# A change to a kernel

A Trainium2 kernel in Tile. Each change is traced through the code before it is run; then its result is given, and at the end why.

## The inputs

From the reference program:

~~~python
kernel_name = 'mk_hybrid_d1_jaxref_r4_37da21'
~~~

The reference program's inputs, by name, type and shape:

~~~text
L0_attn_a_x: float32 [2, 2048, 256]
L0_attn_a_Wqkv: float32 [256, 192]
L0_attn_a_Wout: float32 [64, 256]
L0_attn_a_bout: float32 [256]
L0_attn_b_Wq: float32 [256, 256]
L0_attn_b_bq: float32 [256]
L0_attn_b_Wk: float32 [256, 256]
L0_attn_b_bk: float32 [256]
L0_attn_b_Wv: float32 [256, 256]
L0_attn_b_bv: float32 [256]
L0_attn_b_Wo: float32 [256, 256]
L0_attn_b_bo: float32 [256]
L0_ffn_ln_gamma: float32 [256]
L0_ffn_ln_beta: float32 [256]
L0_ffn_abel_w: float32 [256, 256]
L0_ffn_abel_b: float32 [256]
L0_ffn_moe_gate_w: float32 [256, 8]
L0_ffn_moe_gate_b: float32 [8]
L0_ffn_ew1: float32 [8, 256, 512]
L0_ffn_eb1: float32 [8, 512]
L0_ffn_ew2: float32 [8, 512, 256]
L0_ffn_eb2: float32 [8, 256]
L0_ffn_gens: float32 [3, 256, 256]
L0_ffn_gc_w: float32 [512, 1]
L0_ffn_gc_b: float32 [1]
~~~

## The kernel

This version passes the check below. Parts that the changes do not touch are left out, as marked.

~~~python
import math
from contextlib import ExitStack
import numpy as np
import concourse.bass as bass
import concourse.tile as tile
from concourse import mybir
from concourse.bass import ds
from concourse.masks import make_identity, make_causal_mask, make_upper_triangular
F32 = mybir.dt.float32
F16 = mybir.dt.float16
BF16 = mybir.dt.bfloat16
I32 = mybir.dt.int32
U32 = mybir.dt.uint32
AF = mybir.ActivationFunctionType
ALU = mybir.AluOpType
AX = mybir.AxisListType
PSUM = bass.MemoryType.PSUM
DRAM = bass.MemoryType.DRAM
PE = mybir.EngineType.PE
P = 128
NB = 2
SEQ = 2048
NT = SEQ // P
C = 256
NE = 8
HID = 512
NJ = 2 * NT + NE - 1
C1 = C + 1
ND = C + NE
# ... lines 30 to 36 stand in the diff
SIG = 2.0 ** -(9 + LNXS)
LNP = 14 * math.log(2.0)
MAGIC = 0x5F3759DF
class Op:
    __slots__ = ("eng", "fn", "cost", "xfer", "idx", "group", "succs", "need", "est", "done", "set")
# ... lines 42 to 48 stand in the diff
        self.free = dict.fromkeys(self.ENGS, 0.0)
        self.dma = self.hw = 0.0
        self.group = self.set = None
# ... lines 52 to 62 left out
        ps, pn = dims[0]
# ... lines 64 to 96 left out
    def add(self, eng, fn, outs, ins, cost, xfer=0.0, group=None, const=(), tables=None):
        if self.direct:
            return fn()
        o = Op()
        o.eng, o.fn, o.cost, o.xfer, o.group, o.set = eng, fn, cost, xfer, group, tables
        o.idx, o.succs, o.est, o.done = self.n, [], 0.0, False
        self.n += 1
        preds = set()
        rins = [self.region(a) for a in ins]
        routs = [self.region(a) for a in outs]
        for r in rins + [self.region(a) for a in const]:
            for q, w in self.writes.get(r[0], ()):
                if self.meet(r, q):
                    preds.add(w)
        for r in routs:
            ws, rs = self.writes.setdefault(r[0], []), self.reads.setdefault(r[0], [])
            for rec in (ws, rs):
                keep = []
                for q, w in rec:
                    if self.meet(r, q) and not (rec is ws and group is not None and group == w.group):
                        preds.add(w)
                        if group is None and self.covers(r, q):
                            continue
                    keep.append((q, w))
                rec[:] = keep
        for r in rins:
            self.reads.setdefault(r[0], []).append((r, o))
        for r in routs:
            self.writes[r[0]].append((r, o))
        o.need = 0
        for w in preds:
            if not w.done:
                w.succs.append(o)
                o.need += 1
            else:
                o.est = max(o.est, w.est)
        self.ops.append(o)
        return o
    def flush(self, until=None):
        free = self.free
# ... lines 137 to 142 left out
        stop = None
        while left:
            best = None
# ... lines 146 to 151 stand in the diff
            if stop is not None and t >= stop:
                break
            o = min(
                (o for o in ready[e] if o.est <= t + self.SLACK),
# ... lines 156 to 162 stand in the diff
                self.set = o.set
            free[e] = t + cost
            if o.xfer:
                if e in ("SP", "ACT"):
# ... lines 167 to 185 left out
        out.sort(key=lambda x: x[:2])
        for t, _, o in out:
# ... lines 188 to 201 left out
class Eng:
    def __init__(self, order, name, engine):
        self.o, self.n, self.e = order, name, engine
    def __getattr__(self, m):
        f = getattr(self.e, m)
        def call(*a, **k):
            pos = [x for x in a if isinstance(x, bass.AP)]
            named = [x for n, x in k.items() if isinstance(x, bass.AP) and n not in ("out", "accum_out")]
            if k.get("out") is not None:
                outs, ins = [k["out"]], pos + named
            else:
                outs, ins = [pos[0]], pos[1:] + named
# ... lines 214 to 228 left out
        ps = any(x.space == PSUM for x in outs + ins)
# ... lines 230 to 247 left out
class Ring:
    def __init__(self, alloc, bufs=1):
        self.alloc, self.n, self.bufs, self.at = alloc, bufs, {}, {}
    def tile(self, shape, dt, tag=None, name=None, bufs=None):
        tag = tag or name
        n = 1
        for k in shape[1:]:
            n *= k
        w = n * mybir.dt.size(dt) // 4 if n * mybir.dt.size(dt) % 4 == 0 else n * mybir.dt.size(dt) // 4 + 1
        if tag not in self.bufs:
            self.bufs[tag] = [self.alloc(max(w, 8), f"{tag}_{i}") for i in range(bufs or self.n)]
            self.at[tag] = 0
        b = self.bufs[tag]
        a = b[self.at[tag] % len(b)]
        self.at[tag] += 1
        if dt != F32:
            a = a.bitcast(dt)
        a = a[: shape[0], :n]
        if len(shape) > 2:
            names = "abcd"[: len(shape) - 1]
            a = a.rearrange(f"p ({' '.join(names)}) -> p {' '.join(names)}", **dict(zip(names, shape[1:])))
        return a
def build(tc, I, out, stop=None):
# ... lines 271 to 274 left out
def _build(ctx, tc, I, out, stop):
# ... lines 276 to 278 left out
    cp = pool("const", 1)
    pp = pool("psum", 1, space=PSUM)
    dp = pool("dram", 1, space=DRAM)
    pad = cp.tile([P, 8], F32, name="pad")
    order = Order(lambda: nc.gpsimd.memset(pad[:, 0:1], 0.0))
    build.order = order
    V, S, G, T, Q = (
# ... lines 286 to 288 left out
    def fresh(w, name):
        return cp.tile([P, w], F32, name=name)
    AR = cp.tile([P, ARENA], F32, name="AR")
    ends = {"prep": 0, "work": 0}
    def cut(which):
        def alloc(w, name):
            w = (w + 7) // 8 * 8
            a = AR[:, ends[which] : ends[which] + w]
            ends[which] += w
# ... lines 298 to 304 stand in the diff
        if tag not in banks:
            banks[tag] = [[pp.tile([P, 512], F32, name=f"{tag}{i}") for i in range(bufs)], 0]
        b = banks[tag]
        b[1] += 1
        return b[0][b[1] % bufs]
    def bS():
        return bank("S", 4)
    def bX():
        return bank("X", 2)
    def bO():
        return bank("O", 2)
    def bc(ap, axis, n):
        a = ap.unsqueeze(axis)
        s = list(a.shape)
        s[axis] = n
        return a.to_broadcast(s)
    def const(tile, fn, cost):
        order.add("POOL", fn, [tile], [], cost)
# ... lines 323 to 343 left out
    for e in range(NE):
        G.memset(iota8[:, e : e + 1], float(e))
        if e:
            G.memset(tri8[:, e, 0:e], 1.0)
    iotaj_i = cp.tile([1, NJ], I32, name="iotaj_i")
# ... lines 349 to 354 stand in the diff
        V.tensor_scalar(ti, u.bitcast(I32), 1, None, ALU.logical_shift_right)
        V.tensor_scalar(y.bitcast(I32), ti, -1, MAGIC, ALU.mult, ALU.add)
        for _ in range(3):
# ... lines 358 to 365 stand in the diff
            T.transpose(ps[0:1, j * P : (j + 1) * P], cols[:, j : j + 1], ident)
        mx = sm.tile([1, k], F32, tag="mx", name="mx")
        V.tensor_reduce(mx, ps[0:1, : k * P].rearrange("o (k p) -> o k p", k=k), AX.X, ALU.max)
        return mx
    def fields(mx, k):
        e = sm.tile([1, k], I32, tag="ex", name="ex")
        V.tensor_scalar(e, mx.bitcast(I32), 23, None, ALU.logical_shift_right)
        V.tensor_scalar(e, e, 40, None, ALU.max)
        return e
    def exponents(cols, k):
        return fields(maxima(cols, k), k)
    def powers(dst, fields, k):
        b = sm.tile([1, k], I32, tag="pw", name="pw")
        V.tensor_scalar(b, fields, 23, None, ALU.logical_shift_left)
        ps = bX()
        T.matmul(ps[:, :k], onesr, b.bitcast(F32), start=True, stop=True)
        V.tensor_copy(dst, ps[:, :k])
# ... lines 383 to 389 left out
        S.activation(hi, src, AF.Copy, scale=scale)
        V.scalar_tensor_tensor(lo, src, scale, hi, ALU.mult, ALU.subtract)
    def mm3(ps, lhs, rhs, first=True, last=True):
        seq = [(0, 0), (0, 1), (1, 0)]
        n = 0
        for k in range(2):
            for a, b in seq:
                T.matmul(ps, lhs(a, k), rhs(b, k), start=first and n == 0, stop=last and n == 5)
                n += 1
# ... lines 399 to 407 stand in the diff
            mv[b] = sm.tile([P, NT, 2], F32, tag=f"mv{b}", name="mv", bufs=2)
        for t in ts:
            st = sm.tile([P, 6], F32, tag="st", name="st", bufs=3)
            V.bn_stats(st, X[b][:, t, :])
# ... lines 412 to 419 stand in the diff
        XT = big.tile([P, NT, 4, P], F16, tag="big", name="XT")
        yield XT
        for g0 in range(0, NT, grp):
            ts = range(g0, g0 + grp)
# ... lines 424 to 429 left out
            for h in range(g0, g0 + grp, 2):
                xr = lp.tile([P, 2, 2 * C], F16, tag="xr", name="xr", bufs=2)
# ... lines 432 to 450 left out
    b2r = cp.tile([P, C], BF16, name="b2r")
# ... lines 452 to 455 left out
    gcw = cp.tile([P, 2 * C], F32, name="gcw")
    hgcb = cp.tile([P, 1], F32, name="hgcb")
    sc_kv = cp.tile([P, 2], F32, name="sc_kv")
    sc_d = cp.tile([P, 2], F32, name="sc_d")
    sc_1 = cp.tile([P, 3], F32, name="sc_1")
    sc_2 = cp.tile([P, 3], F32, name="sc_2")
    sc_c = cp.tile([P, 5], F32, name="sc_c")
    def bcast_row(dst, row, q=None):
        (q or G).dma_start(dst, row.to_broadcast([P, row.shape[-1]]))
    def col2(dst, vec, q=None):
        (q or G).dma_start(dst, vec.rearrange("(k p) -> p k", p=P), allow_slow_non_contiguous=True)
    wkv = wp.tile([P, 2, 2, P], F16, name="wkv")
    wqT = wp.tile([64, C], F32, name="wqT")
    wout = wp.tile([64, C], F32, name="wout")
    bout = wp.tile([1, C], F32, name="bout")
    bdm = wp.tile([64, 64], F32, name="bdm")
    const(bdm, lambda: make_block_mask(nc, bdm), 700.0)
# ... lines 473 to 479 stand in the diff
    g255 = wp.tile([P, 1], F32, name="g255")
    col2(gam, I["ln_gamma"])
    col2(bet, I["ln_beta"])
# ... lines 483 to 494 stand in the diff
        scale_pair(sc_kv, mx)
        split(wkv[:, :, 0, :], wkv[:, :, 1, :], f, sc_kv[:, 0:1])
        w255 = wp.tile([64, 1], F32, tag="w255", name="w255")
        V.tensor_copy(w255, wqT[:, C - 1 : C])
        V.tensor_scalar(wqT, wqT, w255, None, ALU.subtract)
    def bias_row(dst, n, wf, b_row):
        ps = bX()
        for k in range(2):
            T.matmul(ps[0:1, :n], bet[:, k : k + 1], wf[:, k, :], start=k == 0, stop=k == 1)
        V.tensor_tensor(dst, ps[0:1, :n], b_row, ALU.add)
    def fold_gamma(wf, n, r):
        V.tensor_scalar(r, r, g255, None, ALU.mult)
        for k in range(2):
# ... lines 508 to 524 stand in the diff
        split(wd[:, :, 0, :], wd[:, :, 1, :], f, sc_d[:, 0:1])
# ... lines 526 to 555 stand in the diff
        V.tensor_scalar(f3[:, 1:2], e1, 14 + LNXS, None, ALU.subtract)
        V.tensor_scalar(f3[:, 2:3], e1, -1, 259, ALU.mult, ALU.add)
        powers(sc_1, f3, 3)
    def prep_w1(st):
        for e in range(NE):
            f = st[:, e % 4]
            Q.dma_start(f, I["ew1"][e].rearrange("(k p) c -> p k c", p=P))
# ... lines 563 to 572 stand in the diff
    s177 = math.sqrt(177.0)
    x1c = x3 * (1 + s177) / 88
    x2c = x3 * (1 + s177) / 352
    x4c = (-271 + 29 * s177) / (315 * x3)
    x5c = 11 * (-1 + s177) / (1260 * x3)
    x6c = 11 * (-9 + s177) / (5040 * x3)
    x7c = (89 - s177) / (5040 * x3 * x3)
    y2c = (857 - 58 * s177) / 630
    Y = [c2(2, C) for g in range(3)]
    YT = [c2(2, C) for g in range(3)]
    id2 = c1(2, C)
    Rx = wp.tile([P, 2, C], F32, name="Rx")
    def mm256(ps, lT, r, n=C):
# ... lines 586 to 592 left out
    def v2(ps):
        return ps.rearrange("p (k c) -> p k c", k=2)
    def squarings():
        for g in range(3):
            ps = bS()
            mm256(ps, YT[g], Y[g])
            V.scalar_tensor_tensor(Y[g], Y[g], 2.0, v2(ps), ALU.mult, ALU.add)
        for g in range(3):
            pt = bS()
            tr256(pt, Y[g])
# ... lines 603 to 658 stand in the diff
            tr256(pt, Y[g])
            S.copy(YT[g], v2(pt))
            yield
        for _ in range(SQ):
# ... lines 663 to 667 left out
        order.flush(until=ends_expm[0])
        order.direct = True
# ... lines 670 to 672 left out
        order.direct = False
    def product():
# ... lines 675 to 677 left out
        ps = bS()
        mm256(ps, YT[1], Y[2])
        V.tensor_copy(Y[1], v2(ps))
        ps = bS()
        mm256(ps, YT[0], Y[1])
        V.tensor_copy(Rx, v2(ps))
# ... lines 684 to 702 stand in the diff
        V.reciprocal(is2, sc_1[:, 2:3])
        V.tensor_tensor(sc_2[:, 1:2], sc_2[:, 1:2], is2, ALU.mult)
        V.tensor_tensor(sc_2[:, 2:3], sc_2[:, 2:3], sc_1[:, 2:3], ALU.mult)
        for e in range(NE):
            f = st[:, e % 4]
            Q.dma_start(f, I["ew2T"][e].rearrange("(k p) c -> p k c", p=P))
            for j in range(4):
                ps = bS()
                for k in range(2):
                    T.matmul(ps[:, :C], f[:, k, j * P : (j + 1) * P], Rx[:, k, :], start=k == 0, stop=k == 1)
# ... lines 713 to 719 stand in the diff
        bf = wp.tile([NE, C], F32, name="bf")
        V.tensor_scalar(bf, ps[:NE, :C], sc_2[:NE, 2:3], None, ALU.mult)
        b3 = wp.tile([NE, 3, C], BF16, name="b3")
        for k in range(3):
# ... lines 724 to 739 stand in the diff
                V.tensor_scalar(t[n][:, k, :], t[n][:, k, :], col[:, k, :], None, ALU.subtract)
            G.dma_start(t[n][:, :, C - 1], I[bn].rearrange("(k p) -> p k", p=P), allow_slow_non_contiguous=True)
        V.tensor_scalar(t["Wq"], t["Wq"], 1.0 / 16.0, None, ALU.mult)
        mm = wp.tile([P, 2], F32, name="mma")
        fg, fv = c1(2, C), c1(2, C)
        ps = bX()
        mm256(ps, t["Wq"], t["Wk"])
        V.tensor_copy(fg, v2(ps))
        ps = bX()
# ... lines 749 to 770 left out
    def a_ctx(b, XT):
        ct = bO()
        for g in range(4):
            ps = bX()
            p3 = ps.rearrange("p (t c) -> p t c", t=4)
# ... lines 776 to 778 left out
            ka = wp.tile([P, 4, 64], F32, tag="ka", name="ka", bufs=2)
            va = wp.tile([P, 4, 64], F32, tag="va", name="va", bufs=2)
            s1 = wp.tile([P, 4, 8], F32, tag="ks", name="ks", bufs=2)
            k4 = p3[:, :, 0:64].rearrange("p t (h d) -> p t h d", h=8)
# ... lines 783 to 789 stand in the diff
            V.tensor_tensor(ka4, ka4, bc(s1, 3, 8), ALU.mult)
            for k in range(4):
                t = 4 * g + k
                T.matmul(ct[:64, :64], va[:, k, :], ka[:, k, :], start=t == 0, stop=t == NT - 1)
# ... lines 794 to 796 left out
        ps = bX()
# ... lines 798 to 804 left out
        mx = sm.tile([P, 1], F32, tag="mxc", name="mxc")
# ... lines 806 to 812 left out
    def a_out(b, XT):
        gt, sc = gw[b]
        for t in range(NT):
            ps = bO()
# ... lines 817 to 855 stand in the diff
            u = sm.tile([P, 2, grp], F32, tag="fu", name="fu")
            r = sm.tile([P, 2, grp], F32, tag="fr", name="fr")
            V.tensor_scalar(u[:, 0, :], mv[b][:, g0 : g0 + grp, 1], EPS, None, ALU.add)
            V.scalar_tensor_tensor(u[:, 1, :], u[:, 0, :], EPS, mv[b][:, g0 : g0 + grp, 1], ALU.mult, ALU.add)
            rsqrt(r.rearrange("p a b -> p (a b)"), u.rearrange("p a b -> p (a b)"), 2 * grp)
            V.tensor_scalar(r1[:, g0 : g0 + grp], r[:, 0, :], 1.0, None, ALU.add)
            V.scalar_tensor_tensor(
                mr[:, g0 : g0 + grp], mv[b][:, g0 : g0 + grp, 0], -1.0, r[:, 0, :], ALU.mult, ALU.mult
            )
# ... lines 865 to 874 stand in the diff
                    ps = bX()
                    mm3(ps[:, :ND], lambda a, c: xt[:, k, 2 * a + c, :], lambda a, c: wd[:, c, a, :])
                    ab = lp.tile([P, C], F32, tag="ab", name="ab", bufs=2)
# ... lines 878 to 883 stand in the diff
        io = bc(iota8, 1, NT)
        m01 = rtile("m01", [P, 2, NT])
        ii = rtile("ii", [P, NT])
        tt = rtile("tt", [P, NT, NE])
        M = rtile("M", [P, 2, NT, NE])
        l2 = rtile("l2", [P, NT, NE])
        cur = lg
        for k in range(2):
# ... lines 892 to 895 left out
            V.tensor_tensor(M[:, k], io, bc(ii, 2, NE), ALU.is_equal)
            if k == 0:
                V.scalar_tensor_tensor(l2, M[:, 0], -3.0e38, lg, ALU.mult, ALU.add)
                cur = l2
# ... lines 900 to 912 stand in the diff
        T.matmul(pr, ltri, Mb, start=True, stop=False)
        for t in range(NT):
            T.matmul(pr[:, t + 1 :, :], ones16, bc(Mb[:, t, :], 1, NT - t), start=False, stop=t == NT - 1)
        ci = rtile("ci", [P, NE], I32)
        V.tensor_scalar(ci, pr[:, NT, :], 127.0, None, ALU.add)
        V.tensor_scalar(ci, ci, 7, None, ALU.logical_shift_right)
        nt = rtile("nt", [P, NE])
        V.tensor_copy(nt, ci)
        pre = rtile("pre", [P, NE, NE])
# ... lines 922 to 943 stand in the diff
                ei = rt.tile([1, NJ], I32, tag="ei", name="ei")
                V.tensor_scalar(ei, ej, float(NE - 1), None, ALU.min)
                s["ei"] = ei
            yield
    serial = [0]
# ... lines 949 to 954 stand in the diff
        xt, ex, hT, yd = {}, {}, {}, []
# ... lines 956 to 962 stand in the diff
            x = xt.pop(j)
            v = ex[j] = [None, f"expert{serial[0]}"]
            serial[0] += 1
# ... lines 966 to 986 left out
        def second(j):
            v, t = ex.pop(j), hT.pop(j)
            p2 = bO()
            for q in range(4):
                th, tl = t[:, 0, q, :], t[:, 1, q, :]
                dyn(
                    p2, lambda th=th: th, lambda q=q: w2x[:, q, ds(v[0] * HID, HID)], [w2r, th], v, HID,
                    start=q == 0, stop=False,
                )
                dyn(
                    p2[:, :C], lambda tl=tl: tl, lambda q=q: w2x[:, q, ds(v[0] * HID, C)], [w2r, tl], v, C,
                    start=False, stop=False,
# ... lines 999 to 1010 stand in the diff
                load(j + 2)
            if j >= DEEP:
                second(j - DEEP)
            if j < NJ:
                first(j)
            if len(yd) > 1:
                store()
# ... lines 1018 to 1045 stand in the diff
        for t in range(NT):
            ps = bO()
            mm3(ps[:, :C], lambda a, c: XT[:, t, 2 * a + c, :], lambda a, c: wv[:, c, a, :])
# ... lines 1049 to 1062 left out
        def scores(i):
# ... lines 1064 to 1084 left out
            l4 = sm.tile([P, 4], F32, tag="l4", name="l4")
            for q, (k, n) in enumerate(ch):
                w = n * P
# ... lines 1088 to 1094 stand in the diff
                pTs.append(pT)
            l = sm.tile([P, 1], F32, tag="l", name="l")
            V.tensor_reduce(l, l4[:, :nch], AX.X, ALU.add)
# ... lines 1098 to 1100 left out
        def values(i):
            ch, pTs, l = st.pop(i)
            po = bO()
            for q, (k, n) in enumerate(ch):
                pT = pTs[q]
                for s in range(n):
                    first, last = q == 0 and s == 0, q == len(ch) - 1 and s == n - 1
# ... lines 1108 to 1121 left out
        for _ in g:
# ... lines 1123 to 1177 left out
    def until(g, mark):
        for v in g:
            yield
            if v == mark:
# ... lines 1182 to 1187 stand in the diff
    weave(c1, f_pre(0, None, 4, 1))
    weave(f_pairs(0, wk), f_pre(1, None, 4, 1), 1, 1)
    weave(f_pairs(1, wk), f_comb(0, wk), 2, 1)
    run(f_comb(1, wk))
# ... lines 1192 to 1200 left out
def layout(inputs):
    a = {k: np.asarray(v) for k, v in inputs.items()}
    pa, pb, pf = "L0_attn_a_", "L0_attn_b_", "L0_ffn_"
# ... lines 1204 to 1227 left out
~~~

## The check

Each version is built for the chip and then run in the instruction-level simulator with its race detector on. The run must end, and the outputs must be finite and agree with the reference within bounds. A version can fail by a data race, a semaphore race, a deadlock, NaN or inf, wrong values, a read of memory that it has not written, or a refusal by the build. The simulator fills memory that was never written with NaN and refuses most reads of bytes that still belong to an earlier tile. Tile gives a tile its slot at its first write; tiles of one tag take their slots in the order in which the code first writes them, while other ready work may be reordered; a deadlock over slots is found when the kernel is built.

## Change 1, to the kernel above

~~~diff
--- before.py
+++ after.py
@@ -30,7 +30,8 @@
 LNXS = 10
 XS = float(2**LNXS)
 EPS = 1e-5
-SQ = 6
+SQ = 4
+W = 2 * C + 8
 DEEP = 3
 ARENA = 8192
 DEBUG = 1
@@ -42,7 +43,7 @@
 class Order:
     ENGS = ("PE", "ACT", "DVE", "POOL", "SP")
     LAT = {"PE": 200.0, "ACT": 145.0, "DVE": 140.0, "POOL": 120.0, "SP": 0.0}
-    DMA_LEAD, DMA_DONE, HWDGE, SLACK, TABLES = 1300.0, 1000.0, 500.0, 60.0, 1300.0
+    DMA_LEAD, DMA_DONE, HWDGE, SLACK, TABLES, AHEAD = 1300.0, 1000.0, 500.0, 60.0, 1300.0, 2500.0
     def __init__(self, spacer):
         self.ops, self.writes, self.reads, self.direct, self.spacer = [], {}, {}, False, spacer
         self.n = 0
@@ -146,6 +147,8 @@
             for e in self.ENGS:
                 if ready[e]:
                     t = max(free[e], min(o.est for o in ready[e]))
+                    if e == "SP":
+                        t = max(t, self.dma - self.AHEAD)
                     if best is None or t < best[0]:
                         best = (t, e)
             t, e = best
@@ -156,7 +159,7 @@
                 key=lambda o: (o.set is not None and self.set is not None and o.set != self.set, o.idx),
             )
             ready[e].remove(o)
-            t = max(free[e], o.est)
+            t = max(t, o.est)
             cost = o.cost
             if o.set is not None and o.set != self.set:
                 cost += self.TABLES
@@ -298,7 +301,8 @@
             assert ends[which] <= ARENA, (which, name, ends)
             return a
         return alloc
-    sm, lp, rt, big = Ring(fresh, 2), Ring(fresh, 2), Ring(fresh, 2), Ring(fresh, 3)
+    sm, lp, rt = Ring(fresh, 2), Ring(fresh, 2), Ring(fresh, 2)
+    big = Ring(lambda w, name: fresh(NT * (C + 2), name), 3)
     wp, wk = Ring(cut("prep")), Ring(cut("work"))
     banks = {}
     def bank(tag, bufs):
@@ -349,6 +353,16 @@
     G.iota(iotaj_i, pattern=[[1, NJ]], base=0, channel_multiplier=0)
     iotaj = cp.tile([1, NJ], F32, name="iotaj")
     V.tensor_copy(iotaj, iotaj_i)
+    idi = cp.tile([P, 2, NT], I32, name="idi")
+    G.iota(idi, pattern=[[1, 2], [2 * P, NT]], base=1, channel_multiplier=2)
+    offi = cp.tile([P, NJ], I32, name="offi")
+    G.iota(offi, pattern=[[P, NJ]], base=2 * SEQ + 1, channel_multiplier=1)
+    zid = cp.tile([P, 1, 2], F32, name="zid")
+    G.memset(zid, 0.0)
+    par = cp.tile([P, NT], F32, name="par")
+    p2 = par.rearrange("p (q a) -> p q a", a=2)
+    G.memset(p2[:, :, 0], 0.0)
+    G.memset(p2[:, :, 1], 1.0)
     def rsqrt(y, u, n):
         ti = sm.tile([P, n], I32, tag="nwi", name="nwi")
         ta = sm.tile([P, n], F32, tag="nwa", name="nwa")
@@ -358,8 +372,8 @@
             V.scalar_tensor_tensor(ta, u, -0.5, y, ALU.mult, ALU.mult)
             V.tensor_tensor(ta, ta, y, ALU.mult)
             V.scalar_tensor_tensor(y, ta, 1.5, y, ALU.add, ALU.mult)
-    def absmax(dst, src):
-        V.tensor_reduce(dst, src, AX.XY if len(src.shape) == 3 else AX.X, ALU.max, apply_absolute_value=True)
+    def absmax(dst, src, e=V):
+        e.tensor_reduce(dst, src, AX.XY if len(src.shape) == 3 else AX.X, ALU.max, apply_absolute_value=True)
     def maxima(cols, k):
         ps = bX()
         for j in range(k):
@@ -399,9 +413,12 @@
     X = [cp.tile([P, NT, C], F32, name=f"X{b}") for b in range(NB)]
     def load_x(b):
         for q in range(4):
-            (Q if q % 2 == 0 else S).dma_start(
+            Q.dma_start(
                 X[b][:, 4 * q : 4 * q + 4, :], I["x"][b, 512 * q : 512 * (q + 1)].rearrange("(t p) c -> p t c", p=P)
             )
+    for _ in range(3):
+        xn = lp.tile([P, C], F32, tag="xn", name="xn", bufs=3)
+        G.memset(xn[:, C - 1 : C], XS)
     mv = {}
     def stats(b, ts, key):
         if ts[0] == 0:
@@ -412,8 +429,7 @@
             V.bn_aggr(mv[b][:, t, :], st)
     def rows(xr, b, t, m, r):
         xn = lp.tile([P, C], F32, tag="xn", name="xn", bufs=3)
-        V.tensor_scalar(xn, X[b][:, t, :], m, r, ALU.subtract, ALU.mult)
-        V.memset(xn[:, C - 1 : C], XS)
+        V.tensor_scalar(xn[:, : C - 1], X[b][:, t, : C - 1], m, r, ALU.subtract, ALU.mult)
         S.copy(xr[:, :C], xn)
         G.tensor_tensor(xr[:, C:], xn, xr[:, :C], ALU.subtract)
     def ln_xt(b, grp):
@@ -473,7 +489,7 @@
     hot = wp.tile([1, P], F32, name="hot")
     G.memset(hot, 0.0)
     G.memset(hot[:, P - 1 : P], 1.0)
-    zt = wp.tile([P, 512], F16, name="zt")
+    zt = wp.tile([P, W], F16, name="zt")
     G.memset(zt, 0.0)
     gam = wp.tile([P, 2], F32, name="gam")
     bet = wp.tile([P, 2], F32, name="bet")
@@ -483,12 +499,12 @@
     G.dma_start(g255, I["ln_gamma"][C - 1 : C].unsqueeze(0).to_broadcast([P, 1]))
     def prep_kv():
         f = c1(2, P)
-        S.dma_start(f, I["Wqkv"][:, 64:192].rearrange("(k p) c -> p k c", p=P))
+        Q.dma_start(f, I["Wqkv"][:, 64:192].rearrange("(k p) c -> p k c", p=P))
         r = carve(w1r, at1, P)
         bcast_row(r, I["Wqkv"][C - 1 : C, 64:192])
-        S.dma_start(wqT, I["WqT"])
-        S.dma_start(wout, I["Wout"])
-        S.dma_start(bout, I["bout"].unsqueeze(0))
+        Q.dma_start(wqT, I["WqT"])
+        Q.dma_start(wout, I["Wout"])
+        Q.dma_start(bout, I["bout"].unsqueeze(0))
         V.tensor_tensor(f, f, bc(r, 1, 2), ALU.subtract)
         mx = sm.tile([P, 1], F32, tag="mxc", name="mxc")
         absmax(mx, f)
@@ -508,17 +524,17 @@
             V.scalar_tensor_tensor(wf[:, k, :], wf[:, k, :], gam[:, k : k + 1], r, ALU.mult, ALU.subtract)
     def prep_dense():
         f = c1(2, ND)
-        S.dma_start(f[:, :, :C], I["abel_w"].rearrange("(k p) c -> p k c", p=P))
-        S.dma_start(f[:, :, C:], I["moe_gate_w"].rearrange("(k p) c -> p k c", p=P))
+        Q.dma_start(f[:, :, :C], I["abel_w"].rearrange("(k p) c -> p k c", p=P))
+        Q.dma_start(f[:, :, C:], I["moe_gate_w"].rearrange("(k p) c -> p k c", p=P))
         r = carve(w1r, at1, ND)
         bcast_row(r[:, :C], I["abel_w"][C - 1 : C, :])
         bcast_row(r[:, C:], I["moe_gate_w"][C - 1 : C, :])
         br = carve(w1r, at1, ND)[0:1, :]
-        S.dma_start(br[:, :C], I["abel_b"].unsqueeze(0))
-        S.dma_start(br[:, C:], I["moe_gate_b"].unsqueeze(0))
+        Q.dma_start(br[:, :C], I["abel_b"].unsqueeze(0))
+        Q.dma_start(br[:, C:], I["moe_gate_b"].unsqueeze(0))
         bias_row(br, ND, f, br)
         fold_gamma(f, ND, r)
-        S.dma_start(f[P - 1 : P, 1, :], br)
+        Q.dma_start(f[P - 1 : P, 1, :], br)
         mx = sm.tile([P, 1], F32, tag="mxc", name="mxc")
         absmax(mx, f)
         scale_pair(sc_d, mx)
@@ -526,30 +542,40 @@
         bcast_row(gcw, I["gc_wT"])
         G.dma_start(hgcb, I["gc_b"].unsqueeze(0).to_broadcast([P, 1]))
         V.tensor_scalar(hgcb, hgcb, 0.5, None, ALU.mult)
-    mxw1 = wp.tile([P, NE], F32, name="mxw1")
-    mxw2 = wp.tile([P, NE], F32, name="mxw2")
-    w1f = [None] * NE
+    ssq = wp.tile([P, 2, NE], F32, name="ssq")
+    onec = wp.tile([P, 1], F32, name="onec")
+    G.memset(onec, 1.0)
+    def squares(dst, f):
+        junk = wp.tile([P, 2, HID], BF16, name="junk")
+        S.activation(junk, f, AF.Square, accum_out=dst)
+    def root(e):
+        V.tensor_scalar(e, e, 127, None, ALU.add)
+        V.tensor_scalar(e, e, 1, None, ALU.logical_shift_right)
     def stage():
         return big.tile([P, 4, 2, HID], F32, tag="big", name="STG")
     def prep_w1_max(st):
         for e in range(NE):
             f = st[:, e % 4]
-            (Q, S)[e % 2].dma_start(f, I["ew1"][e].rearrange("(k p) c -> p k c", p=P))
-            absmax(mxw1[:, e : e + 1], f)
+            Q.dma_start(f, I["ew1"][e].rearrange("(k p) c -> p k c", p=P))
+            squares(ssq[:, 0, e : e + 1], f)
             yield
         m = wp.tile([P, 4], F32, name="mw1")
         V.memset(m, 0.0)
-        V.tensor_reduce(m[:, 0:1], mxw1, AX.X, ALU.max)
+        V.tensor_reduce(m[:, 0:1], ssq[:, 0, :], AX.X, ALU.max)
         absmax(m[:, 1:2], gam)
         absmax(m[:, 2:3], bet)
         eb = carve(w1r, at1, HID)[0:NE, :]
-        S.dma_start(eb, I["eb1"])
+        Q.dma_start(eb, I["eb1"])
         absmax(m[0:NE, 3:4], eb)
         mx = maxima(m, 4)
+        wm = fields(mx[:, 0:1], 1)
+        root(wm)
+        V.tensor_scalar(wm, wm, 1, None, ALU.add)
+        V.tensor_scalar(wm, wm, 23, None, ALU.logical_shift_left)
         q = sm.tile([1, 2], F32, tag="qw1", name="qw1")
         V.tensor_scalar(q[:, 0:1], mx[:, 1:2], 2.0, None, ALU.mult)
         V.scalar_tensor_tensor(q[:, 0:1], mx[:, 2:3], float(C), q[:, 0:1], ALU.mult, ALU.add)
-        V.scalar_tensor_tensor(q[:, 0:1], q[:, 0:1], mx[:, 0:1], mx[:, 3:4], ALU.mult, ALU.add)
+        V.scalar_tensor_tensor(q[:, 0:1], q[:, 0:1], wm.bitcast(F32), mx[:, 3:4], ALU.mult, ALU.add)
         e1 = fields(q[:, 0:1], 1)
         f3 = sm.tile([1, 3], I32, tag="sf3", name="sf3")
         V.tensor_scalar(f3[:, 0:1], e1, -1, 268, ALU.mult, ALU.add)
@@ -563,10 +589,10 @@
             r = wp.tile([P, HID], F32, tag="w1r", name="w1r", bufs=2)
             bcast_row(r, I["ew1"][e, C - 1 : C, :])
             br = wp.tile([1, HID], F32, tag="w1b", name="w1b", bufs=2)
-            S.dma_start(br, I["eb1"][e : e + 1, :])
+            Q.dma_start(br, I["eb1"][e : e + 1, :])
             bias_row(br, HID, f, br)
             fold_gamma(f, HID, r)
-            S.dma_start(f[P - 1 : P, 1, :], br)
+            Q.dma_start(f[P - 1 : P, 1, :], br)
             split(w1[:, :, 0, e, :], w1[:, :, 1, e, :], f, sc_1[:, 0:1])
             yield
     x3 = 2.0 / 3.0
@@ -603,56 +629,67 @@
             S.copy(YT[g], v2(pt))
     def load_gens():
         for g in range(3):
-            (Q, S)[g % 2].dma_start(Y[g], I["gens"][g].rearrange("(k p) c -> p k c", p=P))
-            (S, Q)[g % 2].dma_start(YT[g], I["gensT"][g].rearrange("(k p) c -> p k c", p=P))
+            Q.dma_start(Y[g], I["gens"][g].rearrange("(k p) c -> p k c", p=P))
+            Q.dma_start(YT[g], I["gensT"][g].rearrange("(k p) c -> p k c", p=P))
         V.memset(id2, 0.0)
         for k in range(2):
             V.tensor_copy(id2[:, k, k * P : (k + 1) * P], ident)
-    nI = None
+    nI = cp.tile([1, 2], I32, name="nI")
+    coef = cp.tile([P, 8], F32, name="coef")
+    for i, v in enumerate((x1c, x5c, x2c, x3, x6c, y2c, 1.0)):
+        G.memset(coef[:, i : i + 1], v)
     def expm():
-        cs = wp.tile([P, 3, 2], F32, name="cs")
-        for g in range(3):
-            V.tensor_reduce(cs[:, g, :], YT[g], AX.X, ALU.add, apply_absolute_value=True)
-        mx = sm.tile([P, 1], F32, tag="mxc", name="mxc")
-        absmax(mx, cs)
-        e = exponents(mx, 1)
-        nonlocal nI
-        nI = cp.tile([1, 2], I32, name="nI")
-        V.tensor_scalar(nI[:, 0:1], e, 125 + SQ, None, ALU.subtract)
-        V.tensor_scalar(nI[:, 0:1], nI[:, 0:1], 0, 40, ALU.max, ALU.min)
-        V.tensor_scalar(nI[:, 1:2], nI[:, 0:1], -1, 127 - SQ, ALU.mult, ALU.add)
-        scE = wp.tile([P, 1], F32, name="scE")
-        powers(scE, nI[:, 1:2], 1)
-        for g in range(3):
-            V.tensor_scalar(Y[g], Y[g], scE, None, ALU.mult)
-            V.tensor_scalar(YT[g], YT[g], scE, None, ALU.mult)
         A2, A4, Z = ([c2(2, C) for g in range(3)] for _ in range(3))
         ZT = [c1(2, C) for g in range(3)]
+        cs = wp.tile([P, 2, 3, 2], F32, name="cs")
+        for g in range(3):
+            V.tensor_reduce(cs[:, 0, g, :], Y[g], AX.X, ALU.add, apply_absolute_value=True)
         for g in range(3):
             ps = bS()
             mm256(ps, YT[g], Y[g])
-            V.tensor_copy(A2[g], v2(ps))
+            V.tensor_reduce(cs[:, 1, g, :], v2(ps), AX.X, ALU.add, apply_absolute_value=True)
+            S.copy(A2[g], v2(ps))
         for g in range(3):
             pt = bS()
             tr256(pt, A2[g])
             S.copy(ZT[g], v2(pt))
-            V.tensor_scalar(Z[g], Y[g], x1c, None, ALU.mult)
-            V.scalar_tensor_tensor(Z[g], A2[g], x2c, Z[g], ALU.mult, ALU.add)
+        mx2 = wp.tile([P, 2], F32, name="mx2")
+        V.tensor_reduce(mx2, cs, AX.XY, ALU.max)
+        e = exponents(mx2, 2)
+        q = sm.tile([1, 2], I32, tag="se", name="se")
+        V.tensor_scalar(q[:, 0:1], e[:, 1:2], 4, 15 - 5 * 126, ALU.mult, ALU.add)
+        V.tensor_tensor(q[:, 0:1], q[:, 0:1], e[:, 0:1], ALU.add)
+        V.tensor_scalar(q[:, 0:1], q[:, 0:1], 0, 57, ALU.max, ALU.mult)
+        V.tensor_scalar(q[:, 0:1], q[:, 0:1], 9, None, ALU.logical_shift_right)
+        V.tensor_scalar(q[:, 0:1], q[:, 0:1], SQ, 50, ALU.max, ALU.min)
+        V.tensor_scalar(nI[:, 0:1], q[:, 0:1], SQ, None, ALU.subtract)
+        V.tensor_scalar(q[:, 1:2], q[:, 0:1], -2, 127, ALU.mult, ALU.add)
+        V.tensor_scalar(q[:, 0:1], q[:, 0:1], -1, 127, ALU.mult, ALU.add)
+        c = wp.tile([P, 2], F32, name="scE")
+        powers(c, q, 2)
+        V.tensor_scalar(coef[:, 0:2], coef[:, 0:2], c[:, 0:1], None, ALU.mult)
+        V.tensor_scalar(coef[:, 2:7], coef[:, 2:7], c[:, 1:2], None, ALU.mult)
+        def k(i):
+            return coef[:, i : i + 1]
+        for g in range(3):
+            V.tensor_scalar(Z[g], Y[g], k(0), None, ALU.mult)
+            V.scalar_tensor_tensor(Z[g], A2[g], k(2), Z[g], ALU.mult, ALU.add)
             ps = bS()
             mm256(ps, ZT[g], Z[g])
-            V.tensor_copy(A4[g], v2(ps))
+            S.activation(A4[g], v2(ps), AF.Copy, scale=k(6))
         for g in range(3):
-            V.scalar_tensor_tensor(Z[g], A2[g], x3, A4[g], ALU.mult, ALU.add)
+            V.scalar_tensor_tensor(Z[g], A2[g], k(3), A4[g], ALU.mult, ALU.add)
             pt = bS()
             tr256(pt, Z[g])
             S.copy(ZT[g], v2(pt))
             V.tensor_scalar(Z[g], id2, x4c, None, ALU.mult)
-            V.scalar_tensor_tensor(Z[g], Y[g], x5c, Z[g], ALU.mult, ALU.add)
-            V.scalar_tensor_tensor(Z[g], A2[g], x6c, Z[g], ALU.mult, ALU.add)
+            V.scalar_tensor_tensor(Z[g], Y[g], k(1), Z[g], ALU.mult, ALU.add)
+            V.scalar_tensor_tensor(Z[g], A2[g], k(4), Z[g], ALU.mult, ALU.add)
             V.scalar_tensor_tensor(Z[g], A4[g], x7c, Z[g], ALU.mult, ALU.add)
             ps = bS()
             mm256(ps, ZT[g], Z[g])
-            V.scalar_tensor_tensor(Y[g], A2[g], y2c, Y[g], ALU.mult, ALU.add)
+            V.tensor_scalar(Y[g], Y[g], c[:, 0:1], None, ALU.mult)
+            V.scalar_tensor_tensor(Y[g], A2[g], k(5), Y[g], ALU.mult, ALU.add)
             V.tensor_tensor(Y[g], Y[g], v2(ps), ALU.add)
         for g in range(3):
             pt = bS()
@@ -684,19 +721,24 @@
     def prep_w2_max(st):
         for e in range(NE):
             f = st[:, e % 4]
-            (Q, S)[e % 2].dma_start(f, I["ew2T"][e].rearrange("(k p) c -> p k c", p=P))
-            absmax(mxw2[:, e : e + 1], f)
+            Q.dma_start(f, I["ew2T"][e].rearrange("(k p) c -> p k c", p=P))
+            squares(ssq[:, 1, e : e + 1], f)
             yield
     def prep_w2(st):
-        mm = wp.tile([P, 2], F32, name="mm")
-        V.tensor_reduce(mm[:, 0:1], mxw2, AX.X, ALU.max)
-        absmax(mm[:, 1:2], Rx)
-        e2 = exponents(mm, 2)
+        ps = bX()
+        T.matmul(ps[0:1, :NE], onec, ssq[:, 1, :], start=True, stop=True)
+        sw = sm.tile([1, 1], F32, tag="sw", name="sw")
+        V.tensor_reduce(sw, ps[0:1, :NE], AX.X, ALU.max)
+        ew = fields(sw, 1)
+        root(ew)
+        mm = wp.tile([P, 1], F32, name="mm")
+        absmax(mm, Rx)
+        er = exponents(mm, 1)
         es = sm.tile([1, 1], I32, tag="es", name="es")
-        V.tensor_tensor(es, e2[:, 0:1], e2[:, 1:2], ALU.add)
+        V.tensor_tensor(es, ew, er, ALU.add)
         f3 = sm.tile([1, 3], I32, tag="sf3", name="sf3")
-        V.tensor_scalar(f3[:, 0:1], es, -1, 386, ALU.mult, ALU.add)
-        V.tensor_scalar(f3[:, 1:2], es, 132, None, ALU.subtract)
+        V.tensor_scalar(f3[:, 0:1], es, -1, 390, ALU.mult, ALU.add)
+        V.tensor_scalar(f3[:, 1:2], es, 136, None, ALU.subtract)
         V.tensor_copy(f3[:, 2:3], f3[:, 0:1])
         powers(sc_2, f3, 3)
         is2 = sm.tile([P, 1], F32, tag="is2", name="is2")
@@ -713,7 +755,7 @@
                 split(w2[:, j, e, 0, :], w2[:, j, e, 1, :], ps[:, :C], sc_2[:, 0:1])
                 yield
         eb = wp.tile([P, 2, NE], F32, name="eb")
-        S.dma_start(eb, I["eb2T"].rearrange("(k p) c -> p k c", p=P))
+        Q.dma_start(eb, I["eb2T"].rearrange("(k p) c -> p k c", p=P))
         ps = bX()
         for k in range(2):
             T.matmul(ps[:NE, :C], eb[:, k, :], Rx[:, k, :], start=k == 0, stop=k == 1)
@@ -724,16 +766,16 @@
             V.tensor_copy(b3[:, k, :], bf)
             if k < 2:
                 V.tensor_tensor(bf, bf, b3[:, k, :], ALU.subtract)
-            S.dma_start(b2r[k * NE : (k + 1) * NE, :], b3[:, k, :])
+            Q.dma_start(b2r[k * NE : (k + 1) * NE, :], b3[:, k, :])
         yield
     def prep_attn():
         t = {}
         for i, n in enumerate(("Wq", "Wk", "Wv", "WoT")):
             t[n] = c1(2, C)
-            (S, Q)[i % 2].dma_start(t[n], I[n].rearrange("(k p) c -> p k c", p=P))
+            Q.dma_start(t[n], I[n].rearrange("(k p) c -> p k c", p=P))
         col = wp.tile([P, 2, 1], F32, name="wcol")
         bor = wp.tile([1, C], F32, name="bor")
-        S.dma_start(bor, I["bo"].unsqueeze(0))
+        Q.dma_start(bor, I["bo"].unsqueeze(0))
         for n, bn in (("Wq", "bq"), ("Wk", "bk"), ("Wv", "bv")):
             V.tensor_copy(col, t[n][:, :, C - 1 : C])
             for k in range(2):
@@ -783,7 +825,7 @@
             ka4 = ka.rearrange("p t (h d) -> p t h d", h=8)
             V.tensor_reduce(s1, k4, AX.X, ALU.max)
             V.tensor_tensor(ka4, k4, bc(s1, 3, 8), ALU.subtract)
-            V.tensor_scalar(va, p3[:, :, 64:128], sc_kv[:, 1:2], None, ALU.mult)
+            S.activation(va, p3[:, :, 64:128], AF.Copy, scale=sc_kv[:, 1:2])
             S.activation(ka, ka, AF.Exp, scale=sc_kv[:, 1:2])
             V.tensor_reduce(s1, ka4, AX.X, ALU.add)
             V.reciprocal(s1, s1)
@@ -817,39 +859,47 @@
             mm3(ps[:, :C], lambda a, c: XT[:, t, 2 * a + c, :], lambda a, c: gt[:, c, a, :])
             V.scalar_tensor_tensor(X[b][:, t, :], ps[:, :C], sc[:, 1:2], X[b][:, t, :], ALU.mult, ALU.add)
             yield
-    xs = [dp.tile([(NJ + 1) * P, 2 * C], F16, name=f"xs{b}") for b in range(NB)]
-    ys = [dp.tile([NJ * P, C], F32, name=f"ys{b}") for b in range(NB)]
+    xs = [dp.tile([NJ * P, W], F16, name=f"xs{b}") for b in range(NB)]
+    ys = [dp.tile([2 * SEQ + NJ * P, C], F32, name=f"ys{b}") for b in range(NB)]
     abd = [dp.tile([SEQ, C], F32, name=f"abd{b}") for b in range(NB)]
     def clear(b):
-        for q in range(10):
-            n = (NJ + 1) // 10
-            Q.dma_start(xs[b][q * n * P : (q + 1) * n * P, :].rearrange("(n p) c -> p n c", p=P), bc(zt, 1, n))
+        for q in range(0, NJ, 3):
+            Q.dma_start(xs[b][q * P : (q + 3) * P, :].rearrange("(n p) c -> p n c", p=P), bc(zt, 1, 3))
+    def clear_ids(b):
+        for a in range(2):
+            Q.dma_start(
+                xs[b][:, a * (W - 4) : a * (W - 4) + 4].bitcast(F32).rearrange("(j p) w -> p j w", p=P),
+                zid.to_broadcast([P, NJ, 2]), allow_slow_non_contiguous=True,
+            )
     fs = {}
     def scatter(b, last, at, row):
         key = f"sc{b}{last}"
         def go():
             ins = nc.gpsimd.indirect_dma_start(
-                out=xs[b], out_offset=bass.IndirectOffsetOnAxis(ap=at.bitcast(U32), axis=0), in_=row, in_offset=None
+                out=xs[b].rearrange("r (q c) -> (r q) c", c=4),
+                out_offset=bass.IndirectOffsetOnAxis(ap=at.bitcast(U32), axis=0), in_=row, in_offset=None,
             )
             tc.declare_no_dep(ins.ins, group=key, reason="the rows of a batch go to places of their own")
             tc.add_to_no_dep_group(key, ins.ins)
         order.add("POOL", go, [xs[b]], [at, row], 1040.0, 370.0, group=key)
-    def gather(b, y, at):
+    def put(b, key, y, at):
         def go():
-            nc.gpsimd.indirect_dma_start(
-                out=y, out_offset=None, in_=ys[b], in_offset=bass.IndirectOffsetOnAxis(ap=at.bitcast(U32), axis=0)
+            ins = nc.gpsimd.indirect_dma_start(
+                out=ys[b], out_offset=bass.IndirectOffsetOnAxis(ap=at.bitcast(U32), axis=0), in_=y, in_offset=None
             )
-        order.add("POOL", go, [y], [at, ys[b]], 1040.0, 370.0)
+            tc.declare_no_dep(ins.ins, group=key, reason="each pair of a batch has a row of its own, and so has each row without one")
+            tc.add_to_no_dep_group(key, ins.ins)
+        order.add("POOL", go, [ys[b]], [at, y], 1040.0, 370.0, group=key)
     def dyn(ps, lhs, rhs, w, v, n, **k):
         order.add("PE", lambda: nc.tensor.matmul(ps, lhs(), rhs(), **k), [ps], [v[1]] + w[1:], max(27.0, n / 2.4) + 1.0, const=w[:1])
     def f_pre(b, wk, grp, last):
         s = {}
         fs[b] = s
-        XR = big.tile([P, NT, 2 * C], F16, tag="big", name="XR")
-        lg = rt.tile([P, NT, NE], F32, tag="lg", name="lg")
-        r1 = rt.tile([P, NT], F32, tag="r1", name="r1")
-        mr = rt.tile([P, NT], F32, tag="mr", name="mr")
-        s.update(r1=r1, mr=mr)
+        XR = big.tile([P, NT // 2, 2 * W - 8], F16, tag="big", name="XR")
+        XW = XR.bitcast(F32)
+        lg = rt.tile([P, NT, NE], F32, tag="lg", name="lg", bufs=1)
+        r1 = rt.tile([P, NT], F32, tag="r1", name="r1", bufs=1)
+        mr = rt.tile([P, NT], F32, tag="mr", name="mr", bufs=1)
         for g0 in range(0, NT, grp):
             ts = range(g0, g0 + grp)
             stats(b, ts, "f")
@@ -865,10 +915,10 @@
             V.tensor_scalar(r[:, 1, :], r[:, 1, :], XS, None, ALU.mult)
             for h in range(g0, g0 + grp, 2):
                 for k in range(2):
-                    rows(XR[:, h + k, :], b, h + k, mv[b][:, h + k, 0:1], r[:, 1, h + k - g0 : h + k - g0 + 1])
+                    rows(XR[:, h // 2, 4 + k * 2 * C : 4 + (k + 1) * 2 * C], b, h + k, mv[b][:, h + k, 0:1], r[:, 1, h + k - g0 : h + k - g0 + 1])
                 xt = lp.tile([P, 2, 4, P], F16, tag="xr", name="xt", bufs=2)
                 Q.dma_start_transpose(
-                    xt.rearrange("p a b c -> p (a b) c"), XR[:, h : h + 2, :].rearrange("p a b -> p (a b)")
+                    xt.rearrange("p a b c -> p (a b) c"), XR[:, h // 2, 4 : 4 + 4 * C]
                 )
                 for k in range(2):
                     t = h + k
@@ -878,6 +928,9 @@
                     S.activation(ab, ps[:, :C], AF.Gelu, scale=sc_d[:, 1:2])
                     V.tensor_scalar(lg[:, t, :], ps[:, C:ND], sc_d[:, 1:2], None, ALU.mult)
                     Q.dma_start(abd[b][t * P : (t + 1) * P, :], ab)
+                    xb = X[b][:, t, :]
+                    S.activation(xb, xb, AF.Identity, scale=r1[:, t : t + 1], bias=mr[:, t : t + 1])
+                    V.tensor_tensor(xb, xb, ab, ALU.add)
                 yield
         def rtile(tag, shape, dt=F32):
             return rt.tile(shape, dt, tag=tag, name=tag, bufs=1)
@@ -900,13 +953,14 @@
         Mb = rtile("Mb", [P, NT + 1, NE], F16)
         V.memset(Mb[:, NT, :], 0.0)
         V.tensor_tensor(Mb[:, :NT, :], M[:, 0], M[:, 1], ALU.add)
-        wt = rt.tile([P, 2, NT], F32, tag="wt", name="wt")
+        idw = rt.tile([P, 2, NT, 2], F32, tag="idw", name="idw", bufs=1)
+        V.tensor_copy(idw[:, :, :, 0], idi)
         V.tensor_tensor(ii, m01[:, 1, :], m01[:, 0, :], ALU.subtract)
         S.activation(ii, ii, AF.Tanh, scale=0.5)
-        V.tensor_scalar(wt[:, 0, :], ii, -0.5, 0.5, ALU.mult, ALU.add)
-        V.tensor_scalar(wt[:, 1, :], ii, 0.5, 0.5, ALU.mult, ALU.add)
-        V.tensor_scalar(wt, wt, sc_2[:, 1:2], None, ALU.mult)
-        s["wt"] = wt
+        V.tensor_scalar(idw[:, 0, :, 1], ii, -0.5, 0.5, ALU.mult, ALU.add)
+        V.tensor_scalar(idw[:, 1, :, 1], ii, 0.5, 0.5, ALU.mult, ALU.add)
+        V.tensor_scalar(idw[:, :, :, 1], idw[:, :, :, 1], sc_2[:, 1:2], None, ALU.mult)
+        idp = idw.rearrange("p k (q a) w -> p k q a w", a=2)
         yield
         ps = bX()
         pr = ps[:, : (NT + 1) * NE].rearrange("p (t e) -> p t e", e=NE)
@@ -922,22 +976,24 @@
         V.tensor_tensor(pre, tri8, bc(nt, 1, NE), ALU.mult)
         base = rtile("base", [P, NE])
         V.tensor_reduce(base, pre, AX.X, ALU.add)
-        pos = rtile("pos", [P, NT, NE])
+        pos = rtile("l2", [P, NT, NE])
         V.scalar_tensor_tensor(pos, bc(base, 1, NT), float(P), pr[:, :NT, :], ALU.mult, ALU.add)
         p01 = rtile("p01", [P, 2, NT])
         V.tensor_tensor(M, M, bc(pos, 1, 2), ALU.mult)
         V.tensor_reduce(p01, M, AX.X, ALU.add)
         pi = rt.tile([P, 2, NT], I32, tag="pi", name="pi")
-        V.tensor_copy(pi, p01)
-        s["pi"] = pi
+        V.scalar_tensor_tensor(pi, p01, float(W // 4), bc(par, 1, 2), ALU.mult, ALU.add)
         yield
-        for t in range(NT):
-            for k in range(2):
-                scatter(b, last, pi[:, k, t : t + 1], XR[:, t, :])
-            if t == 3:
+        for k, t in ((k, t) for k in range(2) for t in range(NT)):
+            q, a = t // 2, t % 2
+            if a == 0:
+                V.tensor_copy(XW[:, q, 0:2], idp[:, k, q, 0, :])
+                V.tensor_copy(XW[:, q, W - 6 : W - 4], idp[:, k, q, 1, :])
+            scatter(b, last, pi[:, k, t : t + 1], XR[:, q, a * (W - 4) : (a + 1) * (W - 4)])
+            if k == 0 and t == 3:
                 inc = rtile("inc", [1, NE])
                 V.tensor_tensor(inc, base[0:1, :], nt[0:1, :], ALU.add)
-                cmp = rtile("cmp", [1, NJ, NE])
+                cmp = lp.tile([1, NJ, NE], F32, tag="xr", name="cmp", bufs=2)
                 V.tensor_tensor(cmp, bc(iotaj, 2, NE), bc(inc, 1, NJ), ALU.is_ge)
                 ej = rtile("ej", [1, NJ])
                 V.tensor_reduce(ej, cmp, AX.X, ALU.add)
@@ -949,6 +1005,21 @@
     def f_pairs(b, wk):
         s = fs[b]
         ei = s["ei"]
+        key = f"y{serial[0]}"
+        idg = rt.tile([P, 2, NJ, 2], F32, tag="idg", name="idg", bufs=1)
+        for a in range(2):
+            Q.dma_start(
+                idg[:, a],
+                xs[b][:, a * (W - 4) : a * (W - 4) + 4].bitcast(F32).rearrange("(j p) w -> p j w", p=P),
+                allow_slow_non_contiguous=True,
+            )
+        idc = rt.tile([P, NJ, 2], F32, tag="idc", name="idc")
+        V.tensor_tensor(idc, idg[:, 0], idg[:, 1], ALU.add)
+        no = rt.tile([P, NJ], F32, tag="no", name="no", bufs=1)
+        V.tensor_scalar(no, idc[:, :, 0], 0.0, None, ALU.is_equal)
+        V.tensor_tensor(no, no, offi, ALU.mult)
+        to = rt.tile([P, NJ], I32, tag="to", name="to")
+        V.scalar_tensor_tensor(to, no, -1.0, idc[:, :, 0], ALU.add, ALU.add)
         w1x = w1.rearrange("p k h e c -> p k h (e c)")
         w2x = w2.rearrange("p k e h c -> p k (e h c)")
         selx = sel.rearrange("p e c -> p (e c)")
@@ -956,7 +1027,7 @@
         def load(j):
             n = min(2, NJ - j)
             x = wk.tile([P, 4, 2 * P], F16, tag="xq", name="xq", bufs=2)
-            Q.dma_start_transpose(x[:, :, : n * P], xs[b][j * P : (j + n) * P, :])
+            Q.dma_start_transpose(x[:, :, : n * P], xs[b][j * P : (j + n) * P, 4 : 4 + 2 * C])
             for k in range(n):
                 xt[j + k] = x[:, :, k * P : (k + 1) * P]
         def first(j):
@@ -999,12 +1070,12 @@
                 )
             dyn(p2[:, :C], lambda: selx[:, ds(v[0] * P, P)], lambda: b2r, [b2r], v, C, start=False, stop=True)
             y = wk.tile([P, C], F32, tag="y", name="y", bufs=3)
-            S.copy(y, p2[:, C:])
-            V.tensor_tensor(y, p2[:, :C], y, ALU.add)
+            S.activation(y, p2[:, C:], AF.Copy, scale=idc[:, j, 1:2])
+            V.scalar_tensor_tensor(y, p2[:, :C], idc[:, j, 1:2], y, ALU.mult, ALU.add)
             yd.append((j, y))
         def store():
             j, y = yd.pop(0)
-            G.dma_start(ys[b][j * P : (j + 1) * P, :], y)
+            put(b, key, y, to[:, j : j + 1])
         load(0)
         for j in range(NJ + DEEP):
             if j % 2 == 0 and j + 2 < NJ:
@@ -1018,28 +1089,22 @@
             yield
         store()
     def f_comb(b, wk):
-        s = fs[b]
-        pi, wt = s["pi"], s["wt"]
         for t in range(NT):
-            yy = []
-            for k in range(2):
-                y = wk.tile([P, C], F32, tag=f"g{k}", name=f"g{k}", bufs=2)
-                gather(b, y, pi[:, k, t : t + 1])
-                yy.append(y)
+            yy = wk.tile([P, 2, C], F32, tag="yy", name="yy", bufs=2)
+            Q.dma_start(yy, ys[b][2 * t * P : 2 * (t + 1) * P, :].rearrange("(p k) c -> p k c", k=2))
             ua = wk.tile([P, 2, C], F32, tag="ua", name="ua", bufs=2)
             ab, u = ua[:, 0, :], ua[:, 1, :]
             Q.dma_start(ab, abd[b][t * P : (t + 1) * P, :])
-            S.activation(u, yy[0], AF.Copy, scale=wt[:, 0, t : t + 1])
-            V.scalar_tensor_tensor(u, yy[1], wt[:, 1, t : t + 1], u, ALU.mult, ALU.add)
-            g = sm.tile([P, 1], F32, tag="g", name="g")
-            V.scalar_tensor_tensor(yy[0].bitcast(BF16), ua.rearrange("p a c -> p (a c)"), 1.0, gcw, ALU.mult, ALU.mult, accum_out=g)
+            G.tensor_tensor(u, yy[:, 0, :], yy[:, 1, :], ALU.add)
+            g = sm.tile([P, 1], F32, tag="g", name="g", bufs=4)
+            junk = yy[:, 0, :].bitcast(BF16)
+            V.scalar_tensor_tensor(junk, ua.rearrange("p a c -> p (a c)"), 1.0, gcw, ALU.mult, ALU.mult, accum_out=g)
             S.activation(g, g, AF.Tanh, scale=0.5, bias=hgcb)
             V.tensor_scalar(g, g, 0.5, 0.5, ALU.mult, ALU.add)
+            d = yy[:, 1, :]
+            G.tensor_tensor(d, u, ab, ALU.subtract)
             xb = X[b][:, t, :]
-            S.activation(xb, xb, AF.Identity, scale=s["r1"][:, t : t + 1], bias=s["mr"][:, t : t + 1])
-            V.tensor_tensor(u, u, ab, ALU.subtract)
-            V.scalar_tensor_tensor(xb, u, g, xb, ALU.mult, ALU.add)
-            V.tensor_tensor(xb, xb, ab, ALU.add)
+            V.scalar_tensor_tensor(xb, d, g, xb, ALU.mult, ALU.add)
             yield
     def c_main(b, XT, wk):
         VV = big.tile([P, NT, 2, C], F16, tag="big", name="VV")
@@ -1088,7 +1153,7 @@
                 pf = wk.tile([P, 512], F32, tag="h", name="pf", bufs=2)
                 S.activation(pf[:, :w], pss[q][:, :w], AF.Exp, bias=nm, scale=kap, accum_out=l4[:, q : q + 1])
                 ph = wk.tile([P, 1024], F16, tag="hr", name="ph", bufs=2)
-                V.tensor_copy(ph[:, :w], pf[:, :w])
+                S.copy(ph[:, :w], pf[:, :w])
                 V.tensor_tensor(ph[:, w : 2 * w], pf[:, :w], ph[:, :w], ALU.subtract)
                 pT = wk.tile([P, 8, P], F16, tag="hT", name="pT", bufs=4)
                 Q.dma_start_transpose(pT[:, : 2 * n, :], ph[:, : 2 * w])
@@ -1182,6 +1247,8 @@
                 return
     weave(f_pairs(0, wk), f_pre(1, None, 4, 0), 1, 1)
     weave(f_pairs(1, wk), f_comb(0, wk), 2, 1)
+    clear_ids(0)
+    clear_ids(1)
     c0, c1 = attn(0), attn(1)
     weave(f_comb(1, wk), c0)
     run(c0)
~~~

### Trace

1. Hunks in order.
- `SQ` 6→4, `W = 520`; `AHEAD` delays the modelled time of SP ops.
- `big` ring: each buffer is `NT*(C+2)` = 4128 words.
- New constants `idi`, `offi`, `zid`, `par`; `absmax` takes an engine.
- Many `S.dma_start` move to `Q`.
- `xn[:, 255]` is preset in three buffers; `rows` writes 255 columns.
- `zt` widens to `W`.
- `squares` and `root` replace `absmax` for the w1 and w2 scales.
- `expm`: new scaling count, `coef`, two readers of one PSUM bank.
- `va` moves to ScalarE.
- `xs` rows 520 wide, `ys` 4096+`NJ`·128 rows, `clear`, `clear_ids`, `scatter`, `put`.
- `f_pre`: `XR` pair layout, residual update moved here, `idw`, `pi`.
- `f_pairs`: `idg`, `idc`, `to`; weighted `y`; `put`.
- `f_comb`: plain load `yy`, GpSimd adds.
- `S.copy(ph…)`; two `clear_ids` calls.

2. `big` sizes. `XT` and `STG` take 4096 words. `XR` takes 8×1032 halves = 4128 words, an exact fit.

3. `xn` ring. Three `tile` calls visit buffers 0, 1, 2 and each gets `XS` in column 255. The buffers are persistent `cp` tiles, and `rows` no longer writes that column, so `S.copy(xr[:, :C], xn)` reads 256 written values.

4. `XR` layout per pair q: halves 0:4 id of the even tile, 4:516 even data, 516:1028 odd data, 1028:1032 id of the odd tile. `XW` has 516 words; `W-6:W-4` = words 514:516 = halves 1028:1032. Scatter sources: a=0 halves 0:516, a=1 halves 516:1032, all written first.
Destination index `pos*130+par` in units of 4 halves: the even row fills columns 0:516, the odd row 4:520. Data lands at 4:516 either way. Largest index 4991·130+1 is below 2^24, and its end is inside `xs`. How the builder treats an indexed view of 4 columns against a 516-wide source cannot be seen from the printed lines.

5. Transpose alignment. The Trainium skill's "DMA: Bandwidth & Descriptors" lists 32-byte SBUF alignment for DMA transposes and requires an SBUF destination. The new source `XR[:, h // 2, 4 : 4 + 4 * C]` starts at byte q·2064+8 of its buffer: 8, 2072, 4136, … 14456. Modulo 32 these are 8 or 24, never 0. Before the change the source started at multiples of 2048. The Trainium skill does not say whether the rule binds the source or only the destination; `xt` and `xq` stay aligned. A refusal is possible, not established. The DRAM source `4 : 4 + 2*C` is not an SBUF operand.

6. Stale ids. `clear` runs q = 0, 3, …, 36 and covers 39 tiles = `NJ`. Its call site is left out. `clear_ids` zeroes both id fields before the second FFN pass. It is added after `f_pairs(1)`, so `Order` sees the `idg` reads first. Each `clear_ids` DMA is 128×39 runs of 8 bytes, about 312 per engine, far below the descriptor limit. A row receives one id, so `idg[:,0]+idg[:,1]` gives the id and weight, or zeros.

7. Targets. `idi` = 1+k+256t+2p; `to` = id−1 = 256t+2p+k for real rows. Empty rows get `offi`−1 = 4096+128j+p, at most 9087, inside 9088 rows. All are unique. `f_comb` reads rows 256t+2p+k as `(p k)`. All 4096 are written, since each token has two slots. The id and weight are fp32 bit patterns carried through fp16 DMAs as bytes; whether the simulator tests those halves for NaN is not visible. Ids up to 4096 have 11 low zero mantissa bits, but a weight's low half can look like an fp16 NaN.

8. Id overwrite for k=1. `V.tensor_copy(XW[:, q, 0:2], …)` overwrites bytes that the k=0 scatters read. `scatter` lists `row` among its inputs, so `Order` adds the edge, and Tile tracks the read. `declare_no_dep` concerns members of the group, and the copy is not one. Pass 0 uses key `sc{b}0`, pass 1 `sc{b}1`.

9. `put` keys. `serial[0]` is read when the generator first advances, and `first` raises it 39 times per call, so keys are y0, y39, y78, y117. The `yy` load follows all puts on `ys[b]`, and the next pass's puts follow those loads. `to` and `idc` have two buffers; `y` has three, with at most two pending in `yd`.

10. Single-buffer tags. `r1` and `mr` are now consumed inside `f_pre`, after `rows` read `X` for the same t. `idw` is consumed by the scatter loop before the next `f_pre`. `pos` reuses `l2`, dead after the top-2 loop (lines 892 to 895 are left out). `cmp` needs 312 words in the `xr` buffer of 512. `sc_2` is still read for the weights at the same point.

11. Combine arithmetic. Old: xb' + g(u−ab) + ab. New: xb' + ab in `f_pre`, plus g·d. `junk` is 512 bf16 over `yy[:,0]`, written after `u` read it; `d` overwrites `yy[:,1]`. GpSimd operands are SBUF only.

12. `squares`. `junk` is 512 words of `prep`, offset by removed tiles only slightly; `zt` takes 8 more words of it after rounding; the arena total cannot be formed. For w1, sqrt(ssq) ≥ max|w|; `root` gives floor((e+127)/2) and +1 makes an upper bound. For w2 the Frobenius norm times 16·max|Rx| bounds each product, 4 bits in place of 8, which matches 386→390. The scaled value stays below 2^16 only in the worst case, and typically far under. That `accum_out` may go onto unwritten `ssq` is likely: the passing `l4` use has the same form on fresh ring buffers, which supports but does not prove it.

13. `expm` count. With e0, e1 the fields of ‖Y‖ and ‖Y²‖, q = ((4e1+e0−615)·57)>>9. The sum log2 bound+15 is divided by about 9, not 5. The bound is ‖Y‖·‖Y²‖⁴ ≥ ‖Y⁹‖, so the ninth root is the right one, and +15/9 adds about 1.7 squarings. Example e0=129, e1=130: 34·57>>9 = 3, raised to 4. Scaling with c = 2^−s: `Z` = x1c·cY + x2c·c²A2, `A4` scaled by k(6) = c², and `Y` scaled by c before the y2c term. This matches the old polynomial. Truncation with fewer squarings depends on the data and stays near fp32 level. `AX.XY` on `cs` [P,2,3,2] leaves [P,2].

14. PSUM. `V.tensor_reduce` and `S.copy` both read `ps`. The Trainium skill's "PSUM — Partial Sum Buffer" counts read against read as a collision; Tile serializes two engines on one bank of a tile. The same closes `va` against the VectorE reads of `p3`.

15. Space. Growth: `big` 384 B, `idi`/`offi`/`par` about 350 B, `idw`, `idg`, `idc`, `to`, `no` about 2 KiB, less `pos`, `cmp`, single buffers. `yy` equals `g0`+`g1` at 1024 words. Net growth is small.

16. Weighing. No fault certain on the printed lines was found. The open risks, by order of meeting: a build refusal of the unaligned transpose source or the 4-column scatter view, then NaN-looking id halves, then values. The riskiest access is the k=1 id overwrite, closed by `order.add("POOL", go, [xs[b]], [at, row], …)`. The forecast is a pass, with refusal the leading alternative.

Verdict before the run: it passes the check (chance of passing: 52 in 100).

### Result

The version produced NaN or inf.

~~~text
NonfiniteError: big_0_121 has 25 nan elements, 0.037851259689922485%
~~~

## Trying a fix

Step 7 found it. 25 of 0.03785% is 66048 = 128 × 516 elements, `scatter`'s source `row` in `XR`: weight halves tested as fp16. An F32 view is honest: a finite fp16 high half cannot give a word exponent 255. Other id transfers already use F32.

~~~diff
--- before.py
+++ after.py
@@ -877,6 +877,6 @@
         def go():
             ins = nc.gpsimd.indirect_dma_start(
-                out=xs[b].rearrange("r (q c) -> (r q) c", c=4),
-                out_offset=bass.IndirectOffsetOnAxis(ap=at.bitcast(U32), axis=0), in_=row, in_offset=None,
+                out=xs[b][:, :].bitcast(F32).rearrange("r (q c) -> (r q) c", c=2),
+                out_offset=bass.IndirectOffsetOnAxis(ap=at.bitcast(U32), axis=0), in_=row.bitcast(F32), in_offset=None,
             )
             tc.declare_no_dep(ins.ins, group=key, reason="the rows of a batch go to places of their own")
~~~

Each source becomes 258 words: two fp32 words of id and weight and 256 pairs of finite fp16 values, none of them an fp32 NaN. The index unit stays 8 bytes, now 2 words, so `pi` still fits, and the bytes moved are the same. `Order` keeps its old operands. Slice, `bitcast`, `rearrange` is the form `clear_ids` uses. The remaining risk is a later fault in the gathered ids, a race or the values; a pass is more likely. Chance of passing: 66 in 100.

The patched version passed the check.

The run bears out the dtype of the scatter's view as the cause. It does not show why 25 weights matched, and the patched version was not run on a chip. The patch moves the same bytes to the same places and only quiets the check, though with the view that the id loads already use. It adds no order and gives up nothing of the change. The printed transposes of `xs` and `XR` leave the id columns out.

## Why change 1 failed

The rule follows from the element count in the message and from the patch that passed: the simulator tests a DMA's source in the dtype of the view that the DMA is given. An fp32 word read as two fp16 values shows a NaN when either half has bits 14 to 10 all ones and a nonzero mantissa. An id's halves never do; a weight's low half can. Uniform bits would give about 4 such weights in 128, so the low bits of these weights were probably not uniform. The earlier kernel scattered only genuine fp16 values.

The page on DMA that step 5 names treats an ordinary DMA as a memcpy, and as a cast only between differing dtypes, so on a chip these bytes would likely have arrived unchanged and only the checker objects (not run on a chip).

The trace in hindsight. Step 7 reached the cause and left it open: "whether the simulator tests those halves for NaN is not visible". It did not weigh that the check names "NaN or inf" among the failures beside the finite outputs. It never estimated the frequency: about 1 in 32 per weight, 128 weights per scatter, 32 scatters per `f_pre`, so for evenly spread low bits such a pattern was practically certain. `XR` declared `F16`, written through `XW = XR.bitcast(F32)` and passed to `scatter` as `XR`, showed this in print. Step 7's "11 low zero mantissa bits" should be 12, which leaves its conclusion on ids as it is. Step 12's "stays below 2^16 only in the worst case" is also wrong: its own bound, with the 390 in `f3`, keeps the scaled products below 2^15 in every case.

Step 16 ranked this behind a refusal and still forecast a pass. It called the k=1 id overwrite the riskiest access, which was not where the run failed. The refusals of steps 4 and 5 did not occur: the run reached the scatter, and the patched version passed with the transpose source `XR[:, h // 2, 4 : 4 + 4 * C]` unchanged, which settles nothing about the chip.

To carry over. When a change packs words of one dtype into a tile that a DMA reads through a view of another float dtype, work out whether their bits can read as NaN or inf in that view (for fp16, an all-ones exponent in a 16-bit half), and multiply that chance by the number of words moved. A view in which every element is finite moves the same bytes and passes the test.
